# Stack of self-attention, cross-attention and feed-forward layers over eight batches

A Trainium2 kernel in raw Bass, and a series of changes to it. Each change is traced through the code, then its result is given.

The kernel runs seven attention stages and three feed-forward blocks on eight batches, with `x` held in SBUF throughout. Every engine walks the same list of schedule events and issues only its own share of each, inside hardware loops where a segment has more than one trip. The PE fills PSUM banks; ScalarE and the DVE drain them, the DVE adds the residuals, and the Pool normalises the softmax, shares with the DVE the split of weights and context into high and low float32r parts, and builds the masks. The SP engine issues the DMAs. Explicit semaphores order the engines, with wait counts computed from the stage, batch, unit and loop variable `p`.

## The kernel

This version passes the check below. Parts that the changes do not touch are left out, as marked.

~~~python
from collections import namedtuple
from contextlib import ExitStack
import numpy as np
import concourse.bass as bass
from concourse import mybir
B, T, C = 8, 112, 256
S2, E = 375, 192
SP = S2 + 1
KM = S2 // 3
H = 16
PAIR = 2 * T
NPAIR = B // 2
CHUNK = 4 * T
EPS = 1e-5
MASKED = -1e38
LAG_T, LAG_A = 2, 3
NP_, WQ = 4, 512
Stage = namedtuple("Stage", "i self_ small ln res q k v o items loop_items end_items qscale escale nscale")
def make_stages():
    W = 1024
    L0s = dict(i=0, self_=True, small=False, ln=0, res=0, q=(0, 0, W), k=(1, 0, W), v=(2, 0, W), o=(3, 0, C),
               loop_items=((5, 4), (6, 5)), end_items=((4, 0), (7, 1)), qscale=0.125, escale=1.0, nscale=1.0)
# ... lines 23 to 35 left out
FF = namedtuple("FF", "value gate out ln res bias act early late")
FFS = {
# ... lines 38 to 41 left out
FIRST_ITEMS = ((0, 0), (1, 1), (2, 2), (3, 3))
N_LN = 10
Ev = namedtuple("Ev", "kind st a b par batch n seg prev", defaults=(None,) * 7)
def affine(c0, c1=0):
    return (c0, c1)
def at(c, p, plus=0):
    return c[0] + plus + c[1] * p if c[1] else c[0] + plus
DONE_KINDS = {"q": "q_lo", "k": "k_lo", "v": "v_ready", "wo": "x_ready", "ff2": "x_ready", "lnt": "hT_ready",
              "ffg": "gelu_ready", "ffa": "hid_ready"}
class Shape:
    def __init__(self, st):
        self.G = 4 if st.self_ else 1
        self.NU = H // self.G
        self.HPT = 4 if st.small else 2
        self.NT = H // self.HPT
        self.M = 32 if st.small else 64
        self.keys = T if st.self_ else S2
        self.KT = 1 if st.self_ else 3
        self.krows = T if st.self_ else KM
        self.VH = H * self.M // 512
        self.NV = self.VH * self.KT
        self.NO = 1 if st.small else 2
def build_schedule():
# ... lines 65 to 74 left out
    def kv_pieces(st, tb, tp, with_k, with_q):
        sh = shapes[st.i]
        qs = [Ev("q", st, a=t, batch=tp) for t in range(sh.NT)] if with_q else []
        ks = [Ev("k", st, a=t, batch=tp if st.self_ else tb) for t in range(sh.NT)] if with_k else []
        vs = [Ev("v", st, a=hf, b=m, batch=tb) for hf in range(sh.VH) for m in range(sh.KT)]
        return qs, ks, vs
# ... lines 81 to 146 left out
    def prologue(st):
        qs, ks, vs = kv_pieces(st, affine(0), affine(0), True, True)
        zero = [Ev("zero", st, batch=affine(0))] if st.small and st.self_ else []
        return zero + [e for pair in zip(qs, ks) for e in pair] + vs
# ... lines 151 to 201 left out
    for p0, p1, events in segs:
# ... lines 203 to 228 left out
        for k in made:
            made[k] += made_here[k] * (p1 - p0)
    return stages, shapes, base, segments, item_done
ITEM_OF = {
    0: dict(q=0, k=1, v=2, o=3), 1: dict(q=4, k=5, v=6, o=7), 2: dict(q=11, k=12, v=13, o=14),
    3: dict(q=15, k=16, v=17, o=18), 4: dict(q=22, k=23, v=24, o=25), 5: dict(q=26, k=26, v=27, o=27),
    6: dict(q=28, k=29, v=29, o=28),
}
FF_ITEMS = {1: (8, 9, 10), 3: (19, 20, 21), 6: (None, 30, 31)}
def program(nc, x_in, ctxT, wts, lnp, bo, bff, bsm, mask_s, mask_x, out):
    F32, F32R, I32, U8 = mybir.dt.float32, mybir.dt.float32r, mybir.dt.int32, mybir.dt.uint8
    ACT, ALU, AX = mybir.ActivationFunctionType, mybir.AluOpType, mybir.AxisListType
    stages, shapes, base, segments, item_done = build_schedule()
    with ExitStack() as ctx:
        def sb(name, shape, dt=F32):
            return ctx.enter_context(nc.sbuf_tensor(name, shape, dt))
        def sem(name):
            return ctx.enter_context(nc.semaphore(name))
        x = sb("x", [T, B, C])
        hT_hi, hT_lo = sb("hT_hi", [128, 2, B * T], F32R), sb("hT_lo", [128, 2, B * T], F32R)
        W = sb("W", [128, 6, 2, 2048], F32R)
        wraw = sb("wraw", [128, 2, WQ])
        KS = sb("KS", [128, H, SP], F32R)
        V = sb("V", [128, 3, 1024])
        QH, QL = sb("QH", [128, H, PAIR], F32R), sb("QL", [128, H, PAIR], F32R)
        AOT_hi, AOT_lo = sb("AOT_hi", [128, 8, T], F32R), sb("AOT_lo", [128, 8, T], F32R)
        P = sb("P", [128, NP_, CHUNK])
        PT = sb("PT", [128, 2, CHUNK])
        src = sb("src", [128, 3 * SP], F32R)
        craw = V[:, 2, 0:2 * SP].rearrange("p (k n) -> p k n", k=2)
        cst = sb("cst", [128, 3, SP])
        hn = sb("hn", [T, 2, C])
        tmp, full = sb("tmp", [T, C]), sb("full", [128, 2, T])
        bo_b = sb("bo_b", [T, 2, C])
        mask_words = sb("mask_words", [T, 2, SP // 4], I32)
        maskf = cst[0:T, 0:2, :]
        causal = sb("causal", [T, T])
        ident = sb("ident", [128, 128])
        lnp_sb, bff_sb, bsm_sb = sb("lnp_sb", [128, N_LN, 2, 2]), sb("bff_sb", [128, 40]), sb("bsm_sb", [128, 6, 4])
        nmax, rawmax = sb("nmax", [T, NP_, 4]), sb("rawmax", [T, 4])
        rsum, rinv = sb("rsum", [T, NP_, 4]), sb("rinv", [T, NP_, 4])
        bn6, mv = sb("bn6", [T, 6]), sb("mv", [T, 2, 2])
        ve, rstd, mhalf = sb("ve", [T, 2]), sb("rstd", [T, 2]), sb("mhalf", [T, 1])
        ctx_split = nc.dram_tensor("ctx_split", [B, 128, 3 * SP], F32).ap()
        def bank(name):
            return ctx.enter_context(nc.psum_tensor(name, [128, 512], F32))
# ... lines 275 to 315 left out
        block = ctx.enter_context(nc.Block())
        def unit(e, p, u=None):
            sh = shapes[e.st.i]
            u = e.a if u is None else u
            return at(affine(base["u"][e.st.i] + e.par * sh.NU + u, 2 * sh.NU), p)
        def unit_ring(e, u=None):
            return (e.a if u is None else u) % 4
        def of_batch(e, p, per):
            return at(affine(per * e.batch[0], per * e.batch[1]), p)
        def k_tiles_before(e, p):
            sh = shapes[e.st.i]
            step = sh.NT if e.st.self_ else 2 * sh.NT
            off = 0 if e.st.self_ else e.par * sh.NT
            return at(affine(base["k"][e.st.i] + off, step), p)
        def wait(eng, s, n):
            if type(n) is int and n <= 0:
                return
            eng.wait_ge(s, n)
        def wait_apart(eng, s, n):
            if type(n) is not int:
                n = eng.to_reg(n)
            elif n <= 0:
                return
            eng.wait_ge(const_ready, 1)
            eng.wait_ge(s, n)
        def made_by(e):
# ... lines 342 to 353 left out
        def bank_of(e):
            return e.n[0] % 2
        def walk(eng, emit):
            for p0, p1, events in segments:
                if p1 - p0 > 1:
                    with eng.Fori(p0, p1) as p:
                        for e in events:
                            emit(e, p)
                else:
                    for e in events:
                        emit(e, p0)
        def w_view(slot, hl, col, n):
            return W[:, slot, hl, col:col + n]
        def hidden(buf):
            return buf[:, :, :].rearrange("p h n -> p (h n)")[:, 0:8 * CHUNK].rearrange("p (t n) -> p t n", t=8)
        def k_rewritable(e, p):
            st = e.st
            sh = shapes[st.i]
            if e.batch[1] == 0:
                return base["u"][st.i]
            last_unit = (e.a * sh.HPT + sh.HPT - 1) // sh.G
            if e.kind == "q" or st.self_:
                return at(affine(base["u"][st.i] + (2 * e.batch[0] - 1) * sh.NU + last_unit + 1, 2 * sh.NU), p)
            return at(affine(base["u"][st.i] + (e.batch[0] - 1) * sh.NU + last_unit + 1, 2 * sh.NU), p)
        def ff_before(st):
            done = [FFS[i].res for i in FFS if i < st.i]
            return 8 * (max(done) + 1) if done else 0
        def gelu_buf(i):
            return P[:, :, :].rearrange("p a n -> p (a n)")[:, i * CHUNK:(i + 1) * CHUNK]
        @block.sync
        def _(sp):
            sp.dma_start(lnp_sb[:, :, :, :], lnp).then_inc(consts_in, 16)
            sp.dma_start(bff_sb[:, :], bff).then_inc(consts_in, 16)
            sp.dma_start(bsm_sb[:, :, :], bsm).then_inc(consts_in, 16)
            sp.dma_start(x[:, :, :], x_in).then_inc(x_in_sem, 16)
            for i in range(2):
                sp.dma_start(bo_b[:, i, :], bo[i:i + 1, :].broadcast_to([T, C])).then_inc(bo_in, 16)
            def emit(e, p):
                st = e.st
                if e.kind == "w":
                    buf = e.n[0] % 2
                    if e.n[1] or e.n[0] > 1:
                        wait_apart(sp, w_lo, at(e.n, p, -1))
                    col = at(affine(e.batch[0] * WQ, e.batch[1] * WQ), p)
                    sp.dma_start(wraw[:, buf, :], wts[e.a, :, bass.ds(col, WQ)]).then_inc(wraw_in[buf], 16)
                elif e.kind == "src":
                    wait_apart(sp, v_ready, base["v"][st.i] + of_batch(e, p, shapes[st.i].NV))
                    sh = shapes[st.i]
                    if st.self_:
                        wait_apart(sp, hT_ready, 8 * st.ln + of_batch(e, p, 1) + 1)
                        sv = src[:, 0:4 * T].bitcast(F32).rearrange("p (a k t) -> p a k t", a=2, k=2)
                        tok = of_batch(e, p, T)
                        sp.dma_start(sv[:, 0, :, :], hT_hi[:, :, bass.ds(tok, T)].bitcast(F32)).then_inc(src_in, 16)
                        sp.dma_start(sv[:, 1, :, :], hT_lo[:, :, bass.ds(tok, T)].bitcast(F32)).then_inc(src_in, 16)
                    else:
                        wait_apart(sp, k_lo, base["k"][st.i] + of_batch(e, p, sh.NT))
                        sp.wait_ge(ctx_out, 16 * (B - 1) if st.i == 1 and e.batch == affine(0) else 16 * B)
                        n = 3 * SP // 2
                        for h in range(2):
                            sp.dma_start(src[:, h * n:(h + 1) * n].bitcast(F32),
                                         ctx_split[bass.ds(of_batch(e, p, 1), 1), :, h * n:(h + 1) * n]
                                         .rearrange("a p n -> (a p) n")).then_inc(src_in, 16)
                elif e.kind == "mask":
                    words = shapes[st.i].keys // 4 if st.self_ else SP // 4
                    wait_apart(sp, maxed, unit(e, p, -shapes[st.i].NU))
                    msrc = mask_s if st.self_ else mask_x
                    sp.dma_start(mask_words[:, e.par, 0:words],
                                 msrc[bass.ds(of_batch(e, p, 1), 1), :].broadcast_to([T, words])).then_inc(mask_in[e.par], 16)
                elif e.kind == "ctx":
                    b = of_batch(e, p, 1)
                    wait_apart(sp, ctx_lo, b)
                    wait_apart(sp, ctx_lo2, b)
                    sp.dma_start(craw[:, :, :], ctxT[:, bass.ds(b, 1), :, :].rearrange("p b k t -> p (b k) t")).then_inc(craw_in, 16)
                    wait_apart(sp, ctx_lo, b + 1)
                    wait_apart(sp, ctx_lo2, b + 1)
                    sp.dma_start(ctx_split[bass.ds(b, 1), :, :].rearrange("a p n -> (a p) n"),
                                 cst[:, :, :].rearrange("p a n -> p (a n)")).then_inc(ctx_out, 16)
                if e.kind == "ff2" and st.i == 6:
                    sp.wait_ge(x_ready, 8 * e.a + e.batch[0] + 1)
                    b = e.batch[0]
                    sp.dma_start(out[:, b, :], x[:, b, :]).then_inc(out_done, 16)
                if e.kind == "bo":
                    sp.wait_ge(x_ready, 8 * (e.a - 1))
                    sp.dma_start(bo_b[:, e.a % 2, :], bo[e.a:e.a + 1, :].broadcast_to([T, C])).then_inc(bo_in, 16)
            walk(sp, emit)
            sp.wait_ge(out_done, 16 * B)
        @block.tensor
        def _(pe):
            def mm(o, l, r, first, last):
                return nc.tensor.matmul(o, l, r, start=first, stop=last)
            def accumulate(o, passes):
                for i, (l, r) in enumerate(passes):
                    ins = mm(o, l, r, i == 0, i == len(passes) - 1)
                return ins
            done = {"q_lo": q_lo, "k_lo": k_lo, "v_ready": v_ready, "x_ready": x_ready, "hT_ready": hT_ready,
                    "gelu_ready": gelu_ready, "hid_ready": hid_ready}
            def piece_start(e, p):
                if e.prev is None:
                    return
                if type(e.prev) is dict:
                    for name, n in e.prev.items():
                        if n != affine(0):
                            wait(pe, done[name], at(n, p))
                    return
                name, n = made_by(e.prev)
                wait(pe, done[name], at(n, p))
            seen = set()
            def weights_ready(item):
                if item not in seen:
                    seen.add(item)
                    pe.wait_ge(w_lo, item_done[item])
            pe.wait_ge(const_ready, 1)
            def emit(e, p):
                st = e.st
                sh = shapes[st.i]
                if e.kind in ("q", "k") and (e.kind == "q" or st.self_):
                    role = st.q if e.kind == "q" else st.k
                    weights_ready(ITEM_OF[st.i][e.kind])
                    tok = of_batch(e, p, PAIR)
                    wait(pe, hT_ready, 8 * st.ln + of_batch(e, p, 2) + 2)
                    piece_start(e, p)
                    slot, col, ks = role
# ... lines 476 to 482 left out
                elif e.kind == "k":
                    weights_ready(ITEM_OF[st.i]["k"])
                    pe.wait_ge(src_in, 32 * 8 * st.i + of_batch(e, p, 32) + 32)
                    piece_start(e, p)
                    slot, col, ks = st.k
# ... lines 488 to 492 left out
                elif e.kind == "v":
                    weights_ready(ITEM_OF[st.i]["v"])
                    pe.wait_ge(src_in, 32 * 8 * st.i + of_batch(e, p, 32) + 32)
                    piece_start(e, p)
                    slot, col, ks = st.v
# ... lines 498 to 507 left out
                elif e.kind == "scores":
                    U = unit(e, p)
                    tile = (e.a * sh.G + sh.G - 1) // sh.HPT
                    if (e.a * sh.G) % sh.HPT == 0:
                        wait(pe, q_lo, at(affine(base["q"][st.i] + tile + 1, sh.NT), p))
                        wait(pe, k_lo, k_tiles_before(e, p) + tile + 1)
                    wait(pe, exped, U - 1)
                    for g in range(sh.G):
                        h = e.a * sh.G + g
# ... lines 517 to 525 left out
                        ins = accumulate(o, passes)
                    ins.then_inc(scored, 1)
                elif e.kind == "trans":
                    U = unit(e, p)
                    wait(pe, normed, U + 1)
                    wait(pe, pt_ready, U - 1)
                    for i in range(sh.G * sh.KT):
                        lhsT = P[0:T, unit_ring(e), i * sh.krows:(i + 1) * sh.krows]
                        ins = nc.tensor.transpose(pT[e.a % 2][0:sh.krows, i * T:(i + 1) * T], lhsT, ident[0:T, 0:T])
                    ins.then_inc(transposed, 1)
                elif e.kind == "av":
                    U = unit(e, p)
# ... lines 538 to 540 left out
                    if e.a % per == 0:
                        A = at(affine(base["a"][st.i] + e.par * sh.NO + o, 2 * sh.NO), p)
                        wait(pe, ao_lo, A - 1)
                        pe.wait_ge(v_ready, at(affine(base["v"][st.i] + e.par * sh.NV + (o + 1) * sh.KT * sh.VH // sh.NO, 2 * sh.NV), p))
                    ob = pO[o if sh.NO == 2 else e.par]
# ... lines 546 to 566 left out
                elif e.kind == "lnt":
                    wait(pe, ln_h, 8 * e.a + of_batch(e, p, 1) + 1)
                    piece_start(e, p)
                    for k in range(2):
# ... lines 571 to 600 left out
        def _(act):
            act.wait_ge(consts_in, 48)
            def emit(e, p):
# ... lines 604 to 606 left out
                if e.kind == "q":
                    act.wait_ge(pieces, at(e.n, p, 1))
                    wait(act, scored, k_rewritable(e, p))
                    if e.batch[1] == 0:
                        wait(act, x_ready, ff_before(st))
                    if st.small:
                        act.wait_ge(q_zero, 3)
# ... lines 614 to 622 left out
                elif e.kind == "k":
                    n = PAIR if st.self_ else SP
                    act.wait_ge(pieces, at(e.n, p, 1))
                    wait(act, scored, k_rewritable(e, p))
                    if e.batch[1] == 0:
                        wait(act, x_ready, ff_before(st))
                    if st.small:
                        act.activation(KS[:, e.a, 0:n], g[:, 0:n], ACT.Identity,
# ... lines 631 to 634 left out
                elif e.kind == "v":
                    act.wait_ge(pieces, at(e.n, p, 1))
                    if e.batch[1] == 0:
                        wait(act, attended, base["u"][st.i])
                        if st.i == 1:
                            act.wait_ge(ctx_lo2, B)
                            act.wait_ge(ctx_lo, B)
                    else:
                        per = sh.NU // sh.VH
                        back = 2 if st.self_ else 1
                        c = affine(base["u"][st.i] + (e.batch[0] - back) * sh.NU + (e.a + 1) * per, 2 * sh.NU)
                        wait(act, attended, at(c, p))
                    slot = (e.batch[0] % 2) if st.self_ else e.b
                    act.activation(V[0:sh.krows, slot, e.a * 512:(e.a + 1) * 512], g[0:sh.krows, :], ACT.Copy).then_inc(v_ready, 1)
                elif e.kind == "scores":
                    U = unit(e, p)
                    act.wait_ge(maxed, U + 1)
                    if not st.small:
                        wait(act, transposed, U - NP_ + 1)
                    for i in range(sh.G):
                        n = sh.keys
# ... lines 656 to 660 left out
                elif e.kind == "trans":
                    U = unit(e, p)
                    act.wait_ge(transposed, U + 1)
                    wait(act, attended, U - 1)
                    n = sh.G * sh.KT * T
                    act.activation(PT[0:sh.krows, e.a % 2, 0:n], pT[e.a % 2][0:sh.krows, 0:n], ACT.Copy).then_inc(pt_ready, 1)
                elif e.kind == "ao":
                    per = sh.NU // sh.NO
                    act.wait_ge(attended, unit(e, p, (e.a + 1) * per - 1) + 1)
                    wait(act, x_ready, 8 * st.res + of_batch(e, p, 1))
                    ob = pO[e.a if sh.NO == 2 else e.par]
                    if st.small:
# ... lines 673 to 685 left out
                elif e.kind == "ffg":
                    ff = FFS[st.i]
                    N = 16 * sorted(FFS).index(st.i) + 8 * e.b + e.a
                    act.wait_ge(pieces, at(e.n, p, 1))
                    col = ff.bias + e.a + (8 if ff.value is not None else 0)
                    if ff.value is not None:
                        wait(act, hid_ready, N - 1 if N % 16 > 1 else N - N % 16)
                        o = gelu_buf(N % 2)
                        if N % 16 < 2:
                            act.wait_ge(transposed, base["u"][st.i + 1])
                    else:
                        wait(act, hid_lo, N - 1)
                        o = PT[:, N % 2, :]
                        if N % 16 < 2:
# ... lines 700 to 704 left out
        def _(dve):
            dve.wait_ge(consts_in, 48)
            dve.wait_ge(const_ready, 1)
            def split_w(e, p):
                buf = e.n[0] % 2
                dve.wait_ge(wraw_in[buf], at(affine(16 * (e.n[0] // 2 + 1), 16 * (e.n[1] // 2)), p))
                wait(dve, pieces, at(e.seg, p))
                col = at(affine(e.batch[0] * WQ, e.batch[1] * WQ), p)
                dve.tensor_copy(W[:, e.b, 0, bass.ds(col, WQ)], wraw[:, buf, :]).then_inc(w_hi, 1)
            def layer_norm(e, p, group):
                n = 8 * group + of_batch(e, p, 1)
                xb = x[:, bass.ds(of_batch(e, p, 1), 1), :].rearrange("p a n -> p (a n)")
                if group:
                    wait_apart(dve, x_ready, n - 7)
                dve.bn_stats(bn6[:, :], xb).then_inc(ln_stats, 1)
                wait_apart(dve, ln_stats, n + 1)
                dve.bn_aggr(mv[:, e.par, :], bn6[:, :]).then_inc(ln_mv, 1)
            def residual(e, p, ps):
                r = 8 * e.a + of_batch(e, p, 1)
                xb = x[:, bass.ds(of_batch(e, p, 1), 1), :].rearrange("p a n -> p (a n)")
                dve.wait_ge(bo_in, 16 * (e.a + 1) if e.a else 32)
                wait(dve, x_ready, r)
                dve.tensor_tensor(tmp[0:T, :], ps, bo_b[:, e.a % 2, :], ALU.add).then_inc(res_tmp, 1)
                dve.wait_ge(res_tmp, r + 1)
                dve.tensor_tensor(xb, xb, tmp[0:T, :], ALU.add).then_inc(x_ready, 1)
            def emit(e, p):
                st = e.st
                sh = shapes[st.i]
                isp = e.n is not None and e.kind != "w"
                g = pG[bank_of(e)] if isp else None
                if e.kind == "w":
                    split_w(e, p)
                elif e.kind == "ln0":
                    if e.batch[0] == 0:
                        dve.wait_ge(x_in_sem, 16)
                    layer_norm(e, p, 0)
                elif e.kind == "q":
                    Q = at(affine(base["q"][st.i] + sh.NT * e.batch[0] + e.a, sh.NT * e.batch[1]), p)
# ... lines 743 to 750 left out
                    else:
                        D = at(affine(base["q"][st.i] + sh.NT * e.batch[0] + e.a, sh.NT * e.batch[1]), p)
# ... lines 753 to 760 left out
                elif e.kind == "k":
                    n = PAIR if st.self_ else SP
                    K = at(affine(base["k"][st.i] + sh.NT * e.batch[0] + e.a, sh.NT * e.batch[1]), p)
                    dve.wait_ge(k_hi, K + 1)
                    if st.small:
                        dve.scalar_tensor_tensor(KS[:, 4 + e.a, 0:n], g[:, 0:n], bsm_sb[:, 1 if st.self_ else 4, e.a:e.a + 1],
                                                 KS[:, e.a, 0:n].bitcast(F32), ALU.add, ALU.subtract).then_inc(k_lo, 1)
                    else:
                        dve.tensor_tensor(KS[64:128, 2 * e.a, 0:n], g[0:64, 0:n], KS[0:64, 2 * e.a, 0:n].bitcast(F32), ALU.subtract)
                        dve.tensor_tensor(KS[0:64, 2 * e.a + 1, 0:n], g[64:128, 0:n], KS[64:128, 2 * e.a + 1, 0:n].bitcast(F32),
                                          ALU.subtract).then_inc(k_lo, 1)
                elif e.kind == "scores":
                    U = unit(e, p)
                    r = unit_ring(e)
                    (wait_apart if st.small else wait)(dve, scored, U + 1)
                    ps = pS[e.a % 2][0:T, 0:sh.G * sh.keys]
                    if not st.small:
                        if sh.G > 1:
                            ps = ps.rearrange("p (g n) -> p g n", g=sh.G)
                        dve.tensor_reduce(nmax[:, r, 0:sh.G], ps, AX.X, ALU.max, negate=True).then_inc(maxed, 1)
                    else:
                        i = U - base["u"][5]
                        if e.a == 0:
                            wait_apart(dve, mask_ready, at(affine(base["m"][st.i] + e.par + 1, 2), p))
                        wait_apart(dve, transposed, U - NP_ + 1)
                        wait_apart(dve, maxed, U)
                        po = P[0:T, r, 0:sh.G * sh.keys]
                        if st.self_:
                            po = po.rearrange("p (g n) -> p g n", g=4)
                            mk = maskf[:, e.par:e.par + 1, 0:T].broadcast_to([T, 4, T])
                            dve.tensor_tensor(po, ps.rearrange("p (g n) -> p g n", g=4), mk, ALU.add).then_inc(masked, 1)
                            dve.wait_ge(masked, i + 1)
                            dve.tensor_reduce(rawmax[:, 0:4], po, AX.X, ALU.max).then_inc(rawmaxed, 1)
# ... lines 794 to 796 left out
                        dve.wait_ge(rawmaxed, i + 1)
                        dve.tensor_scalar(nmax[:, r, 0:sh.G], rawmax[:, 0:sh.G], -st.escale, None, ALU.mult).then_inc(maxed, 1)
                elif e.kind == "norm":
                    U = unit(e, p)
                    dve.wait_ge(exped, U + 1)
                    r = unit_ring(e)
                    dve.reciprocal(rinv[:, r, 0:sh.G], rsum[:, r, 0:sh.G]).then_inc(recip, 1)
                elif e.kind == "ao":
                    A = at(affine(base["a"][st.i] + e.par * sh.NO + e.a, 2 * sh.NO), p)
# ... lines 806 to 820 left out
                elif e.kind == "ctx":
                    b = of_batch(e, p, 1)
                    dve.wait_ge(ctx_hi, b + 1)
                    dve.tensor_tensor(cst[64:128, 2, :].bitcast(F32R), craw[64:128, 1, :], cst[64:128, 2, :],
                                      ALU.subtract).then_inc(ctx_lo2, 1)
                elif e.kind == "lnt":
                    n = 8 * e.a + of_batch(e, p, 1)
                    xb = x[:, bass.ds(of_batch(e, p, 1), 1), :].rearrange("p a n -> p (a n)")
                    dve.wait_ge(ln_rstd, n + 1)
                    dve.tensor_scalar(hn[:, e.par, :], xb, mv[:, e.par, 0:1], rstd[:, e.par:e.par + 1],
                                      ALU.subtract, ALU.mult).then_inc(ln_h, 1)
                    dve.wait_ge(hT_hi_ready, n + 1)
                    for k in range(2):
# ... lines 834 to 838 left out
                    dve.tensor_tensor(hT_lo[:, :, bass.ds(tok, T)], full[:, :, :], hT_hi[:, :, bass.ds(tok, T)].bitcast(F32),
                                      ALU.subtract).then_inc(hT_ready, 1)
                elif e.kind in ("ffg", "ffa"):
                    ff = FFS[st.i]
# ... lines 843 to 845 left out
                    N = 16 * k + 8 * e.b + e.a
                    dve.wait_ge(gelu_ready, N + 1)
                    if ff.value is not None:
# ... lines 849 to 852 left out
                        dve.scalar_tensor_tensor(PT[:, N % 2, :], g[:, 0:CHUNK], bff_sb[:, col:col + 1], gelu_buf(N % 2),
                                                 ALU.add, ALU.mult).then_inc(hid_ready, 1)
                        dve.wait_ge(hid_ready, N + 1)
                    if e.b == 0 and e.a == 0:
                        dve.wait_ge(scored, base["u"][st.i + 1])
                    if e.b == 1 and e.a == 0:
                        dve.wait_ge(x_ready, 8 * ff.res + 4)
                    hid = PT[:, N % 2, :]
                    dve.tensor_copy(hidden(KS)[:, e.a, :], hid).then_inc(hid_hi, 1)
                    dve.wait_ge(hid_hi, N + 1)
                    dve.tensor_tensor(hidden(QH)[:, e.a, :], hid, hidden(KS)[:, e.a, :].bitcast(F32), ALU.subtract).then_inc(hid_lo, 1)
            walk(dve, emit)
        @block.gpsimd
        def _(pool):
# ... lines 867 to 872 left out
            pool.affine_select(out=ident[:, :], in_=ident[:, :], compare_op=ALU.not_equal, fill=1.0,
                               base=0, pattern=[[-1, 128]], channel_multiplier=1).then_inc(const_ready, 1)
            pool.wait_ge(ident0, 4)
            pool.memset(QL[:, :, :].bitcast(F32), 0.0).then_inc(q_zero, 1)
            def rstd_of(e, p, group):
                n = 8 * group + of_batch(e, p, 1)
                wait_apart(pool, ln_mv, n + 1)
                pool.tensor_scalar(ve[:, e.par:e.par + 1], mv[:, e.par, 1:2], EPS, None, ALU.add).then_inc(ln_ve, 1)
                pool.wait_ge(ln_ve, n + 1)
                pool.tensor_tensor(rstd[:, e.par:e.par + 1], ve[:, e.par:e.par + 1], mhalf[:, :], ALU.pow).then_inc(ln_rstd, 1)
            def emit(e, p):
                st = e.st
                sh = shapes[st.i]
                if e.kind == "zero":
                    pool.wait_ge(scored, base["u"][st.i])
                    pool.memset(QH[:, :, :].bitcast(F32), 0.0).then_inc(q_zero, 1)
                    pool.memset(QL[:, :, :].bitcast(F32), 0.0).then_inc(q_zero, 1)
                elif e.kind == "w":
                    wait_apart(pool, w_hi, at(e.n, p, 1))
                    buf = e.n[0] % 2
                    col = at(affine(e.batch[0] * WQ, e.batch[1] * WQ), p)
                    pool.tensor_tensor(W[:, e.b, 1, bass.ds(col, WQ)], wraw[:, buf, :],
                                       W[:, e.b, 0, bass.ds(col, WQ)].bitcast(F32), ALU.subtract).then_inc(w_lo, 1)
                elif e.kind == "norm":
                    U = unit(e, p)
                    r = unit_ring(e)
                    wait_apart(pool, recip, U + 1)
                    for i in range(sh.G):
                        n = sh.keys
                        o = P[0:T, r, i * n:(i + 1) * n]
                        ins = pool.tensor_scalar(o, o, rinv[:, r, i:i + 1], st.nscale, ALU.mult, ALU.mult)
                    ins.then_inc(normed, 1)
                elif e.kind == "ln0":
                    rstd_of(e, p, 0)
                elif e.kind in ("wo", "ff2") and e.a < N_LN - 1:
                    rstd_of(e, p, e.a + 1)
                elif e.kind == "ctx":
                    b = of_batch(e, p, 1)
                    wait_apart(pool, craw_in, 16 * b + 16)
                    wait_apart(pool, ctx_out, 16 * b)
                    for i in range(2):
                        ins = pool.tensor_scalar(cst[:, 2 * i, :].bitcast(F32R), craw[:, i, :], 1.0, 1.0, ALU.mult, ALU.mult)
                    ins.then_inc(ctx_hi, 1)
                    wait_apart(pool, ctx_hi, b + 1)
                    pool.tensor_tensor(cst[:, 1, :].bitcast(F32R), craw[:, 0, :], cst[:, 0, :], ALU.subtract).then_inc(ctx_lo, 1)
                elif e.kind == "mask":
                    m = at(affine(base["m"][st.i] + e.par, 2), p)
                    keys = sh.keys
                    wait_apart(pool, mask_in[e.par], at(affine(8 * base["m"][st.i] + 16, 16), p))
                    wait_apart(pool, maxed, unit(e, p, -sh.NU))
                    mf = maskf[:, e.par, 0:keys]
                    ins = pool.tensor_scalar(mf, mask_words[:, e.par, :].bitcast(U8)[:, 0:keys], MASKED, 1.0, ALU.mult, ALU.mult).then_inc(mask_f, 1)
                    wait_apart(pool, mask_f, m + 1)
                    if st.self_:
                        pool.tensor_tensor(mf, mf, causal[:, :], ALU.add).then_inc(mask_ready, 1)
                    else:
                        pool.tensor_scalar(mf, mf, 1.0, 1.0, ALU.mult, ALU.mult).then_inc(mask_ready, 1)
            walk(pool, emit)
def pack_weights(g):
    def k256(w):
        return w.reshape(2, 128, 1024).transpose(1, 0, 2).reshape(128, 2048)
    def k192(w):
        return np.concatenate([w[:128], np.concatenate([w[128:], w[128:]], 0)], 1)
    def o1024(w):
        return w.reshape(8, 128, 256).transpose(1, 0, 2).reshape(128, 2048)
    def pad_heads(w):
        k = w.shape[0]
        return np.concatenate([w.reshape(k, 16, 16), np.zeros((k, 16, 16), w.dtype)], 2).reshape(k, 512)
    def pad_rows(w):
        return np.concatenate([w.reshape(16, 16, 256), np.zeros((16, 16, 256), w.dtype)], 1).reshape(4, 128, 256) \
            .transpose(1, 0, 2).reshape(128, 1024)
    def tiles(w):
        return w.reshape(2, 128, w.shape[1]).transpose(1, 0, 2).reshape(128, 2 * w.shape[1])
    L0, L1, L2, L3 = ("L%d_xattn_" % i for i in range(4))
    qkv = g[L3 + "qkv_w"]
    items = [k256(g[L0 + "Wq1"]), k256(g[L0 + "Wk1"]), k256(g[L0 + "Wv1"]), o1024(g[L0 + "Wo1"]),
             k256(g[L0 + "Wq2"]), k192(g[L0 + "Wk2"]), k192(g[L0 + "Wv2"]), o1024(g[L0 + "Wo2"]),
             k256(g[L0 + "Wp"][:, :1024]), k256(g[L0 + "Wp"][:, 1024:]), o1024(g[L0 + "Wf"]),
             k256(g[L1 + "wq1"]), k256(g[L1 + "wk1"]), k256(g[L1 + "wv1"]), o1024(g[L1 + "wo1"]),
             k256(g[L1 + "wq2"]), k192(g[L1 + "wk2"]), k192(g[L1 + "wv2"]), o1024(g[L1 + "wo2"]),
             k256(g[L1 + "w_ff1"][:, :1024]), k256(g[L1 + "w_ff1"][:, 1024:]), o1024(g[L1 + "w_ff2"]),
             k256(g[L2 + "Wq"]), k192(g[L2 + "Wk"]), k192(g[L2 + "Wv"]), o1024(g[L2 + "Wo"]),
             k256(np.concatenate([pad_heads(qkv[:, :256]), pad_heads(qkv[:, 256:512])], 1)),
             np.concatenate([tiles(pad_heads(qkv[:, 512:])), pad_rows(g[L3 + "proj_w"])], 1),
             np.concatenate([tiles(pad_heads(g[L3 + "q_w"])), pad_rows(g[L3 + "out_w"])], 1),
             np.concatenate([k192(pad_heads(g[L3 + "k_w"])), k192(pad_heads(g[L3 + "v_w"]))], 1),
             k256(g[L3 + "mlp1_w"]), o1024(g[L3 + "mlp2_w"])]
    return np.stack(items)
def kernel(**inputs):
    import concourse.bacc as bacc
    from concourse.bass_utils import run_bass_kernel_spmd
    g = {k: np.asarray(v) for k, v in inputs.items()}
    L0, L1, L2, L3 = ("L%d_xattn_" % i for i in range(4))
    def cols(v):
        return v.reshape(-1, 128).T
    def small(v):
        return cols(np.concatenate([v.reshape(16, 16), np.zeros((16, 16), v.dtype)], 1).reshape(512))
    def words(m):
        m = np.ascontiguousarray(m).view(np.uint8)
        return np.concatenate([m, np.zeros((B, -m.shape[1] % 4), np.uint8)], 1).view(np.int32)
    norms = [(L0 + "g1", L0 + "b1"), (L0 + "g2", L0 + "b2"), (L0 + "g3", L0 + "b3"),
             (L1 + "ln1_g", L1 + "ln1_b"), (L1 + "ln2_g", L1 + "ln2_b"), (L1 + "ln3_g", L1 + "ln3_b"),
             (L2 + "gamma", L2 + "beta"), (L3 + "ln1_w", L3 + "ln1_b"), (L3 + "ln2_w", L3 + "ln2_b"), (L3 + "ln3_w", L3 + "ln3_b")]
    lnp = np.stack([np.stack([cols(g[a]), cols(g[b])]) for a, b in norms]).transpose(2, 0, 1, 3)
    bo = np.stack([g[n] for n in (L0 + "bo1", L0 + "bo2", L0 + "bf", L1 + "bo1", L1 + "bo2", L1 + "b_ff2", L2 + "bo",
                                  L3 + "proj_b", L3 + "out_b", L3 + "mlp2_b")])
    bff = np.concatenate([cols(g[L0 + "bp"]), cols(g[L1 + "b_ff1"]), cols(g[L3 + "mlp1_b"])], 1)
    qkv_b = g[L3 + "qkv_b"]
    bsm = np.stack([small(v) for v in (qkv_b[:256], qkv_b[256:512], qkv_b[512:], g[L3 + "q_b"], g[L3 + "k_b"], g[L3 + "v_b"])], 1)
    c = g["ctx_768"]
    c = np.concatenate([c, np.zeros((B, SP - S2, E), c.dtype)], 1).transpose(2, 0, 1)
    ctxT = np.stack([c[:128], np.concatenate([c[128:], c[128:]], 0)], 2)
    arrays = {
        "x_in": g["x"].transpose(1, 0, 2), "ctxT": ctxT, "wts": pack_weights(g), "lnp": lnp, "bo": bo, "bff": bff,
        "bsm": bsm, "mask_s": words(g["mask_BxS_bf0"]), "mask_x": words(g["mask_BxS2_bf0"]),
    }
    arrays = {k: np.ascontiguousarray(v) for k, v in arrays.items()}
    nc = bacc.Bacc("TRN2", target_bir_lowering=False, num_devices=1, dynamic_dma_scratch_size=1024)
    aps = [nc.dram_tensor(k, v.shape, mybir.dt.from_np(v.dtype), kind="ExternalInput").ap() for k, v in arrays.items()]
    out = nc.dram_tensor("out", (T, B, C), mybir.dt.float32, kind="ExternalOutput").ap()
    program(nc, *aps, out)
    r = run_bass_kernel_spmd(nc, [arrays], core_ids=[0])
    return np.ascontiguousarray(r.results[0]["out"].transpose(1, 0, 2))
~~~

## The check

Each version is built for the chip and then run in the instruction-level simulator with its race detector on. The run must end, and the outputs must be finite and agree with the reference within bounds. A version can fail by a data race (a PSUM bank conflict among them), a semaphore race, a deadlock, NaN or inf, wrong values, a read of memory that it has not written, or a refusal by the build. The simulator fills memory that was never written with NaN and refuses most reads of bytes that still belong to an earlier tile.

## Change 1, to the kernel above

This one passes the check and is taken as given; some later changes start from it.

~~~diff
--- before.py
+++ after.py
@@ -781,7 +781,7 @@
                     else:
                         i = U - base["u"][5]
                         if e.a == 0:
-                            wait_apart(dve, mask_ready, at(affine(base["m"][st.i] + e.par + 1, 2), p))
+                            dve.wait_ge(mask_ready, at(affine(base["m"][st.i] + e.par + 1, 2), p))
                         wait_apart(dve, transposed, U - NP_ + 1)
                         wait_apart(dve, maxed, U)
                         po = P[0:T, r, 0:sh.G * sh.keys]
~~~

## Change 2, on top of change 1

~~~diff
--- before.py
+++ after.py
@@ -236,7 +236,7 @@
 }
 FF_ITEMS = {1: (8, 9, 10), 3: (19, 20, 21), 6: (None, 30, 31)}
 def program(nc, x_in, ctxT, wts, lnp, bo, bff, bsm, mask_s, mask_x, out):
-    F32, F32R, I32, U8 = mybir.dt.float32, mybir.dt.float32r, mybir.dt.int32, mybir.dt.uint8
+    F32, F32R, U8 = mybir.dt.float32, mybir.dt.float32r, mybir.dt.uint8
     ACT, ALU, AX = mybir.ActivationFunctionType, mybir.AluOpType, mybir.AxisListType
     stages, shapes, base, segments, item_done = build_schedule()
     with ExitStack() as ctx:
@@ -260,7 +260,7 @@
         hn = sb("hn", [T, 2, C])
         tmp, full = sb("tmp", [T, C]), sb("full", [128, 2, T])
         bo_b = sb("bo_b", [T, 2, C])
-        mask_words = sb("mask_words", [T, 2, SP // 4], I32)
+        mu8 = sb("mu8", [T, 2, SP], U8)
         maskf = cst[0:T, 0:2, :]
         causal = sb("causal", [T, T])
         ident = sb("ident", [128, 128])
@@ -414,11 +414,11 @@
                                          ctx_split[bass.ds(of_batch(e, p, 1), 1), :, h * n:(h + 1) * n]
                                          .rearrange("a p n -> (a p) n")).then_inc(src_in, 16)
                 elif e.kind == "mask":
-                    words = shapes[st.i].keys // 4 if st.self_ else SP // 4
+                    keys = shapes[st.i].keys
                     wait_apart(sp, maxed, unit(e, p, -shapes[st.i].NU))
                     msrc = mask_s if st.self_ else mask_x
-                    sp.dma_start(mask_words[:, e.par, 0:words],
-                                 msrc[bass.ds(of_batch(e, p, 1), 1), :].broadcast_to([T, words])).then_inc(mask_in[e.par], 16)
+                    sp.dma_start(mu8[:, e.par, 0:keys],
+                                 msrc[bass.ds(of_batch(e, p, 1), 1), :].broadcast_to([T, keys])).then_inc(mask_in[e.par], 16)
                 elif e.kind == "ctx":
                     b = of_batch(e, p, 1)
                     wait_apart(sp, ctx_lo, b)
@@ -888,7 +888,8 @@
                     pool.memset(QH[:, :, :].bitcast(F32), 0.0).then_inc(q_zero, 1)
                     pool.memset(QL[:, :, :].bitcast(F32), 0.0).then_inc(q_zero, 1)
                 elif e.kind == "w":
-                    wait_apart(pool, w_hi, at(e.n, p, 1))
+                    pool.wait_ge(const_ready, 1)
+                    pool.wait_ge(w_hi, at(e.n, p, 1))
                     buf = e.n[0] % 2
                     col = at(affine(e.batch[0] * WQ, e.batch[1] * WQ), p)
                     pool.tensor_tensor(W[:, e.b, 1, bass.ds(col, WQ)], wraw[:, buf, :],
@@ -896,7 +897,8 @@
                 elif e.kind == "norm":
                     U = unit(e, p)
                     r = unit_ring(e)
-                    wait_apart(pool, recip, U + 1)
+                    pool.wait_ge(const_ready, 1)
+                    pool.wait_ge(recip, U + 1)
                     for i in range(sh.G):
                         n = sh.keys
                         o = P[0:T, r, i * n:(i + 1) * n]
@@ -908,21 +910,27 @@
                     rstd_of(e, p, e.a + 1)
                 elif e.kind == "ctx":
                     b = of_batch(e, p, 1)
-                    wait_apart(pool, craw_in, 16 * b + 16)
-                    wait_apart(pool, ctx_out, 16 * b)
+                    pool.wait_ge(const_ready, 1)
+                    pool.wait_ge(craw_in, 16 * b + 16)
+                    wait(pool, ctx_out, 16 * b)
                     for i in range(2):
-                        ins = pool.tensor_scalar(cst[:, 2 * i, :].bitcast(F32R), craw[:, i, :], 1.0, 1.0, ALU.mult, ALU.mult)
+                        ins = pool.tensor_scalar(cst[:, 2 * i, :], craw[:, i, :], 1.0, 1.0, ALU.mult, ALU.mult)
                     ins.then_inc(ctx_hi, 1)
-                    wait_apart(pool, ctx_hi, b + 1)
-                    pool.tensor_tensor(cst[:, 1, :].bitcast(F32R), craw[:, 0, :], cst[:, 0, :], ALU.subtract).then_inc(ctx_lo, 1)
+                    pool.wait_ge(const_ready, 1)
+                    pool.wait_ge(ctx_hi, b + 1)
+                    pool.tensor_tensor(cst[:, 1, :], craw[:, 0, :], cst[:, 0, :].bitcast(F32), ALU.subtract)
+                    pool.tensor_tensor(cst[64:128, 2, :], craw[64:128, 1, :], cst[64:128, 2, :].bitcast(F32),
+                                       ALU.subtract).then_inc(ctx_lo, 1)
                 elif e.kind == "mask":
                     m = at(affine(base["m"][st.i] + e.par, 2), p)
                     keys = sh.keys
-                    wait_apart(pool, mask_in[e.par], at(affine(8 * base["m"][st.i] + 16, 16), p))
-                    wait_apart(pool, maxed, unit(e, p, -sh.NU))
+                    pool.wait_ge(const_ready, 1)
+                    pool.wait_ge(mask_in[e.par], at(affine(8 * base["m"][st.i] + 16, 16), p))
+                    pool.wait_ge(maxed, unit(e, p, -sh.NU))
                     mf = maskf[:, e.par, 0:keys]
-                    ins = pool.tensor_scalar(mf, mask_words[:, e.par, :].bitcast(U8)[:, 0:keys], MASKED, 1.0, ALU.mult, ALU.mult).then_inc(mask_f, 1)
-                    wait_apart(pool, mask_f, m + 1)
+                    ins = pool.tensor_scalar(mf, mu8[:, e.par, 0:keys], MASKED, 1.0, ALU.mult, ALU.mult).then_inc(mask_f, 1)
+                    pool.wait_ge(const_ready, 1)
+                    pool.wait_ge(mask_f, m + 1)
                     if st.self_:
                         pool.tensor_tensor(mf, mf, causal[:, :], ALU.add).then_inc(mask_ready, 1)
                     else:
@@ -967,9 +975,6 @@
         return v.reshape(-1, 128).T
     def small(v):
         return cols(np.concatenate([v.reshape(16, 16), np.zeros((16, 16), v.dtype)], 1).reshape(512))
-    def words(m):
-        m = np.ascontiguousarray(m).view(np.uint8)
-        return np.concatenate([m, np.zeros((B, -m.shape[1] % 4), np.uint8)], 1).view(np.int32)
     norms = [(L0 + "g1", L0 + "b1"), (L0 + "g2", L0 + "b2"), (L0 + "g3", L0 + "b3"),
              (L1 + "ln1_g", L1 + "ln1_b"), (L1 + "ln2_g", L1 + "ln2_b"), (L1 + "ln3_g", L1 + "ln3_b"),
              (L2 + "gamma", L2 + "beta"), (L3 + "ln1_w", L3 + "ln1_b"), (L3 + "ln2_w", L3 + "ln2_b"), (L3 + "ln3_w", L3 + "ln3_b")]
@@ -984,7 +989,7 @@
     ctxT = np.stack([c[:128], np.concatenate([c[128:], c[128:]], 0)], 2)
     arrays = {
         "x_in": g["x"].transpose(1, 0, 2), "ctxT": ctxT, "wts": pack_weights(g), "lnp": lnp, "bo": bo, "bff": bff,
-        "bsm": bsm, "mask_s": words(g["mask_BxS_bf0"]), "mask_x": words(g["mask_BxS2_bf0"]),
+        "bsm": bsm, "mask_s": g["mask_BxS_bf0"].view(np.uint8), "mask_x": g["mask_BxS2_bf0"].view(np.uint8),
     }
     arrays = {k: np.ascontiguousarray(v) for k, v in arrays.items()}
     nc = bacc.Bacc("TRN2", target_bir_lowering=False, num_devices=1, dynamic_dma_scratch_size=1024)
~~~

Masks are loaded as bytes into `mu8`, several Pool `wait_apart` calls are written out or become `wait`, and the Pool's `ctx` branch drops its `F32R` bitcasts and gains a subtraction on `cst[64:128, 2, :]`. Two things are to be checked: whether the high parts in `cst` are rounded to float32r, and whether `cst[64:128, 2, :]` is reduced exactly once, ordered against the DVE's `ctx` branch.

`cst` comes from `sb("cst", [128, 3, SP])`, so it is F32. Without `.bitcast(F32R)` on the output, multiplying by 1.0 copies `craw` unrounded, and `craw` minus that copy leaves 0 as the low part. This bears on precision; it orders nothing.

For batch 0 the Pool and the DVE both wait for `ctx_hi` at 1, and both then subtract into `cst[64:128, 2, :]`. No line orders one against the other, so those bytes are reduced twice by racing engines.

A further fault lies within the Pool's queue. The subtraction into `cst[:, 1, :]` spans partitions 0 to 127, and core 4 reads 64 to 79. The next one starts at partition 64; core k serves partitions 16k to 16k + 15 of each instruction, and counted from that start core 0 reads 64 to 79. The first carries no increment and no wait separates them. The Trainium skill's GPSIMD page gives that share of a core, and says consecutive Pool instructions are no barrier between cores. Two cores can thus read the same partitions together. This is met first, since it needs only the second subtraction to issue, wherever the DVE stands.

Verdict: it fails with a data race.

Result: the version failed with a data race.

~~~text
RaceCondition: Serialization hazard (Pool instruction with Q7 core 4 reading SBUF partitions 64-79 then Pool instruction with Q7 core 0 reading SBUF partitions 64-79): the earlier instruction is Pool instruction #66 and engine Pool is only synchronized with Pool instructions through #65 when the current instruction issues; two Q7 cores both reading, or both writing, the same 16 SBUF partitions at the same time can corrupt data and hang the Pool engine (seen on trn2 hardware). Make the Pool engine wait for the earlier instruction's completion before it issues the current one.
Earlier instruction:
I-23108 :  PL TensorTensor wait:S[ctx_hi]>=1 out=[dt.float32@cst_set+376:[[1128, 128], [1, 376]]] in=[dt.float32@V_set+2048:[[3072, 128], [1, 376]], dt.float32@cst_set:[[1128, 128], [1, 376]]] op=AluOpType.subtract 
Current instruction:
[cut]
~~~

## Change 3, to the kernel above

~~~diff
--- before.py
+++ after.py
@@ -714,19 +714,18 @@
             def layer_norm(e, p, group):
                 n = 8 * group + of_batch(e, p, 1)
                 xb = x[:, bass.ds(of_batch(e, p, 1), 1), :].rearrange("p a n -> p (a n)")
-                if group:
-                    wait_apart(dve, x_ready, n - 7)
+                dve.wait_ge(const_ready, 1)
                 dve.bn_stats(bn6[:, :], xb).then_inc(ln_stats, 1)
-                wait_apart(dve, ln_stats, n + 1)
+                dve.wait_ge(ln_stats, n + 1)
                 dve.bn_aggr(mv[:, e.par, :], bn6[:, :]).then_inc(ln_mv, 1)
             def residual(e, p, ps):
                 r = 8 * e.a + of_batch(e, p, 1)
                 xb = x[:, bass.ds(of_batch(e, p, 1), 1), :].rearrange("p a n -> p (a n)")
                 dve.wait_ge(bo_in, 16 * (e.a + 1) if e.a else 32)
-                wait(dve, x_ready, r)
                 dve.tensor_tensor(tmp[0:T, :], ps, bo_b[:, e.a % 2, :], ALU.add).then_inc(res_tmp, 1)
                 dve.wait_ge(res_tmp, r + 1)
                 dve.tensor_tensor(xb, xb, tmp[0:T, :], ALU.add).then_inc(x_ready, 1)
+                dve.wait_ge(x_ready, r + 1)
             def emit(e, p):
                 st = e.st
                 sh = shapes[st.i]
~~~

The `x_ready` waits before `bn_stats` in `layer_norm` and at the start of `residual` are removed, `residual` ends with a wait for its own `x_ready` increment, and the `ln_stats` wait becomes plain. Two things are to be checked: whether `bn_stats` reads `x` only after the residual add has landed, and whether each add has finished reading `tmp` before the next residual overwrites it.

The only printed line that raises `x_ready` is the add in `residual`, on the DVE. The removed wait in `layer_norm` asked for `n - 7`, which is 8 × (group − 1) + batch + 1, the count after the matching residual. A DVE stopped there could issue no later residual, so the matching one already stood ahead on its queue. That residual now ends with `dve.wait_ge(x_ready, r + 1)`, the same count, so the queue reaches `bn_stats` only after the add. The Trainium skill's PSUM page says an increment attached to an engine instruction fires on completion. `bn_aggr` still waits for `ln_stats` at `n + 1`.

`tmp` is one buffer. Residual `r` writes it, waits for `res_tmp`, and reads it in the add, which is increment `r + 1` of `x_ready`. The closing wait holds the queue for exactly that increment. Residual 72 waits for 73 before residual 73 writes `tmp`, so the last group, `e.a` = 9, is covered without any `layer_norm`. The wait depends on the DVE's own earlier add alone and cannot lock.

Verdict: it passes the check.

Result: the version passed the check.

## Change 4, to the kernel above

~~~diff
--- before.py
+++ after.py
@@ -723,7 +723,6 @@
                 r = 8 * e.a + of_batch(e, p, 1)
                 xb = x[:, bass.ds(of_batch(e, p, 1), 1), :].rearrange("p a n -> p (a n)")
                 dve.wait_ge(bo_in, 16 * (e.a + 1) if e.a else 32)
-                wait(dve, x_ready, r)
                 dve.tensor_tensor(tmp[0:T, :], ps, bo_b[:, e.a % 2, :], ALU.add).then_inc(res_tmp, 1)
                 dve.wait_ge(res_tmp, r + 1)
                 dve.tensor_tensor(xb, xb, tmp[0:T, :], ALU.add).then_inc(x_ready, 1)
~~~

The DVE's wait on `x_ready` for count `r`, which preceded the write of `tmp` in `residual`, is removed. Two things are to be checked: whether the previous residual's add has finished reading `tmp` before `tmp` is rewritten, in every group including the last, and whether the earlier write of the same batch of `x` is complete before `xb` is read again.

`tmp` is a single `[T, C]` buffer. Residual `r` writes it, waits for `res_tmp` at `r + 1`, and reads it in the add that raises `x_ready`. The next call of `residual` now opens only with a wait on `bo_in`, which counts DMAs. For `e.a` up to 8, `layer_norm` for group `e.a + 1` stands in between and waits for `x_ready` at `n - 7`, which is `r + 1`. `N_LN` is 10 and groups end at 9, as the Pool's `e.a < N_LN - 1` shows, so nothing of the kind follows a residual with `e.a` = 9.

There, residual 72 issues its add. Residual 73 passes `bo_in` at 160 and writes `tmp`. `res_tmp` at 73 proves that residual 72 wrote `tmp`, not that its add has read it. The Trainium skill's VectorE page calls the gap between two ops start-to-start and no data-visibility fence.

The previous write of the same batch of `x` is residual `r - 8`. `layer_norm` of group `e.a` waited for `n - 7`, here `r - 7`, so that write is complete. The unordered overwrite is on `tmp`, in the last group.

Verdict: it fails with a data race.

Result: the version failed with a data race.

~~~text
RaceCondition: Single-core race (core 0)
WRITE(tmp) without proper synchronization with prior op READ(tmp) which is DVE instruction #3722, but this WRITE is only synchronized with DVE instructions through #3721.
Prior Instruction I-22847 : DVE TensorTensor wait:S[res_tmp]>=73 out=[dt.float32@x_set:[[2048, 112], [1, 256]]] in=[dt.float32@x_set:[[2048, 112], [1, 256]], dt.float32@tmp_set:[[256, 112], [1, 256]]] op=AluOpType.add  update:S[x_ready]++1
Current Instruction I-22850 : DVE TensorTensor wait:S[bo_in]>=160 out=[dt.float32@tmp_set:[[256, 112], [1, 256]]] in=[dt.float32@pG1_set:[[512, 112], [1, 256]], dt.float32@bo_b_set+256:[[512, 112], [1, 256]]] op=AluOpType.add  update:S[res_tmp]++1
~~~

## Change 5, on top of change 1

~~~diff
--- before.py
+++ after.py
@@ -236,7 +236,7 @@
 }
 FF_ITEMS = {1: (8, 9, 10), 3: (19, 20, 21), 6: (None, 30, 31)}
 def program(nc, x_in, ctxT, wts, lnp, bo, bff, bsm, mask_s, mask_x, out):
-    F32, F32R, I32, U8 = mybir.dt.float32, mybir.dt.float32r, mybir.dt.int32, mybir.dt.uint8
+    F32, F32R, U8 = mybir.dt.float32, mybir.dt.float32r, mybir.dt.uint8
     ACT, ALU, AX = mybir.ActivationFunctionType, mybir.AluOpType, mybir.AxisListType
     stages, shapes, base, segments, item_done = build_schedule()
     with ExitStack() as ctx:
@@ -260,7 +260,7 @@
         hn = sb("hn", [T, 2, C])
         tmp, full = sb("tmp", [T, C]), sb("full", [128, 2, T])
         bo_b = sb("bo_b", [T, 2, C])
-        mask_words = sb("mask_words", [T, 2, SP // 4], I32)
+        mu8 = sb("mu8", [T, 2, SP], U8)
         maskf = cst[0:T, 0:2, :]
         causal = sb("causal", [T, T])
         ident = sb("ident", [128, 128])
@@ -414,11 +414,11 @@
                                          ctx_split[bass.ds(of_batch(e, p, 1), 1), :, h * n:(h + 1) * n]
                                          .rearrange("a p n -> (a p) n")).then_inc(src_in, 16)
                 elif e.kind == "mask":
-                    words = shapes[st.i].keys // 4 if st.self_ else SP // 4
+                    keys = shapes[st.i].keys
                     wait_apart(sp, maxed, unit(e, p, -shapes[st.i].NU))
                     msrc = mask_s if st.self_ else mask_x
-                    sp.dma_start(mask_words[:, e.par, 0:words],
-                                 msrc[bass.ds(of_batch(e, p, 1), 1), :].broadcast_to([T, words])).then_inc(mask_in[e.par], 16)
+                    sp.dma_start(mu8[:, e.par, 0:keys],
+                                 msrc[bass.ds(of_batch(e, p, 1), 1), :].broadcast_to([T, keys])).then_inc(mask_in[e.par], 16)
                 elif e.kind == "ctx":
                     b = of_batch(e, p, 1)
                     wait_apart(sp, ctx_lo, b)
@@ -723,7 +723,6 @@
                 r = 8 * e.a + of_batch(e, p, 1)
                 xb = x[:, bass.ds(of_batch(e, p, 1), 1), :].rearrange("p a n -> p (a n)")
                 dve.wait_ge(bo_in, 16 * (e.a + 1) if e.a else 32)
-                wait(dve, x_ready, r)
                 dve.tensor_tensor(tmp[0:T, :], ps, bo_b[:, e.a % 2, :], ALU.add).then_inc(res_tmp, 1)
                 dve.wait_ge(res_tmp, r + 1)
                 dve.tensor_tensor(xb, xb, tmp[0:T, :], ALU.add).then_inc(x_ready, 1)
@@ -772,7 +771,7 @@
                 elif e.kind == "scores":
                     U = unit(e, p)
                     r = unit_ring(e)
-                    (wait_apart if st.small else wait)(dve, scored, U + 1)
+                    dve.wait_ge(scored, U + 1)
                     ps = pS[e.a % 2][0:T, 0:sh.G * sh.keys]
                     if not st.small:
                         if sh.G > 1:
@@ -909,7 +908,7 @@
                 elif e.kind == "ctx":
                     b = of_batch(e, p, 1)
                     wait_apart(pool, craw_in, 16 * b + 16)
-                    wait_apart(pool, ctx_out, 16 * b)
+                    wait(pool, ctx_out, 16 * b)
                     for i in range(2):
                         ins = pool.tensor_scalar(cst[:, 2 * i, :].bitcast(F32R), craw[:, i, :], 1.0, 1.0, ALU.mult, ALU.mult)
                     ins.then_inc(ctx_hi, 1)
@@ -919,9 +918,9 @@
                     m = at(affine(base["m"][st.i] + e.par, 2), p)
                     keys = sh.keys
                     wait_apart(pool, mask_in[e.par], at(affine(8 * base["m"][st.i] + 16, 16), p))
-                    wait_apart(pool, maxed, unit(e, p, -sh.NU))
+                    pool.wait_ge(maxed, unit(e, p, -sh.NU))
                     mf = maskf[:, e.par, 0:keys]
-                    ins = pool.tensor_scalar(mf, mask_words[:, e.par, :].bitcast(U8)[:, 0:keys], MASKED, 1.0, ALU.mult, ALU.mult).then_inc(mask_f, 1)
+                    ins = pool.tensor_scalar(mf, mu8[:, e.par, 0:keys], MASKED, 1.0, ALU.mult, ALU.mult).then_inc(mask_f, 1)
                     wait_apart(pool, mask_f, m + 1)
                     if st.self_:
                         pool.tensor_tensor(mf, mf, causal[:, :], ALU.add).then_inc(mask_ready, 1)
@@ -967,9 +966,6 @@
         return v.reshape(-1, 128).T
     def small(v):
         return cols(np.concatenate([v.reshape(16, 16), np.zeros((16, 16), v.dtype)], 1).reshape(512))
-    def words(m):
-        m = np.ascontiguousarray(m).view(np.uint8)
-        return np.concatenate([m, np.zeros((B, -m.shape[1] % 4), np.uint8)], 1).view(np.int32)
     norms = [(L0 + "g1", L0 + "b1"), (L0 + "g2", L0 + "b2"), (L0 + "g3", L0 + "b3"),
              (L1 + "ln1_g", L1 + "ln1_b"), (L1 + "ln2_g", L1 + "ln2_b"), (L1 + "ln3_g", L1 + "ln3_b"),
              (L2 + "gamma", L2 + "beta"), (L3 + "ln1_w", L3 + "ln1_b"), (L3 + "ln2_w", L3 + "ln2_b"), (L3 + "ln3_w", L3 + "ln3_b")]
@@ -984,7 +980,7 @@
     ctxT = np.stack([c[:128], np.concatenate([c[128:], c[128:]], 0)], 2)
     arrays = {
         "x_in": g["x"].transpose(1, 0, 2), "ctxT": ctxT, "wts": pack_weights(g), "lnp": lnp, "bo": bo, "bff": bff,
-        "bsm": bsm, "mask_s": words(g["mask_BxS_bf0"]), "mask_x": words(g["mask_BxS2_bf0"]),
+        "bsm": bsm, "mask_s": g["mask_BxS_bf0"].view(np.uint8), "mask_x": g["mask_BxS2_bf0"].view(np.uint8),
     }
     arrays = {k: np.ascontiguousarray(v) for k, v in arrays.items()}
     nc = bacc.Bacc("TRN2", target_bir_lowering=False, num_devices=1, dynamic_dma_scratch_size=1024)
~~~

Masks are loaded as bytes into `mu8` instead of words, the `x_ready` wait in `residual` is removed, and the waits on `scored`, `ctx_out` and one on `maxed` become plain. Two things are to be checked: whether every byte of `mu8` that the Pool reads comes from the intended mask row, and whether the previous residual's read of `tmp` is ordered before the next write.

The DMA fills `mu8[:, e.par, 0:keys]` from one row of `msrc`, broadcast to 112 partitions: 112 bytes for self-attention, 375 of the 376 for cross-attention. The Pool reads the same `0:keys` after `mask_in[e.par]` has grown by 16 for that mask, 16 more per trip. Before refilling a half within a stage, the SP engine waits for `maxed` at `unit(e, p, -shapes[st.i].NU)`, the end of the batch two earlier that used it. Every byte read belongs to the intended row.

`tmp` has one slot. In `residual` the first `tensor_tensor` writes it and the second reads it, raising `x_ready`. The removed line made the DVE wait for `r` such adds before writing again. Up to `e.a` = 8, `layer_norm` for group `e.a + 1` still waits for `n - 7`, equal to `r + 1`. With `e.a` = 9 there is no group 10, since `N_LN` is 10.

So residual 72 issues its add, and residual 73 meets in `residual` only `bo_in` at 160, a DMA count, before writing `tmp`. Queue order is issue order, not completion. The write is unordered against the read.

Verdict: it fails with a data race.

Result: the version failed with a data race.

~~~text
RaceCondition: Single-core race (core 0)
WRITE(tmp) without proper synchronization with prior op READ(tmp) which is DVE instruction #3722, but this WRITE is only synchronized with DVE instructions through #3721.
Prior Instruction I-22751 : DVE TensorTensor wait:S[res_tmp]>=73 out=[dt.float32@x_set:[[2048, 112], [1, 256]]] in=[dt.float32@x_set:[[2048, 112], [1, 256]], dt.float32@tmp_set:[[256, 112], [1, 256]]] op=AluOpType.add  update:S[x_ready]++1
Current Instruction I-22754 : DVE TensorTensor wait:S[bo_in]>=160 out=[dt.float32@tmp_set:[[256, 112], [1, 256]]] in=[dt.float32@pG1_set:[[512, 112], [1, 256]], dt.float32@bo_b_set+256:[[512, 112], [1, 256]]] op=AluOpType.add  update:S[res_tmp]++1
~~~

## Change 6, on top of change 3

~~~diff
--- before.py
+++ after.py
@@ -236,7 +236,7 @@
 }
 FF_ITEMS = {1: (8, 9, 10), 3: (19, 20, 21), 6: (None, 30, 31)}
 def program(nc, x_in, ctxT, wts, lnp, bo, bff, bsm, mask_s, mask_x, out):
-    F32, F32R, I32, U8 = mybir.dt.float32, mybir.dt.float32r, mybir.dt.int32, mybir.dt.uint8
+    F32, F32R, U8 = mybir.dt.float32, mybir.dt.float32r, mybir.dt.uint8
     ACT, ALU, AX = mybir.ActivationFunctionType, mybir.AluOpType, mybir.AxisListType
     stages, shapes, base, segments, item_done = build_schedule()
     with ExitStack() as ctx:
@@ -260,7 +260,7 @@
         hn = sb("hn", [T, 2, C])
         tmp, full = sb("tmp", [T, C]), sb("full", [128, 2, T])
         bo_b = sb("bo_b", [T, 2, C])
-        mask_words = sb("mask_words", [T, 2, SP // 4], I32)
+        mu8 = sb("mu8", [T, 2, SP], U8)
         maskf = cst[0:T, 0:2, :]
         causal = sb("causal", [T, T])
         ident = sb("ident", [128, 128])
@@ -414,11 +414,11 @@
                                          ctx_split[bass.ds(of_batch(e, p, 1), 1), :, h * n:(h + 1) * n]
                                          .rearrange("a p n -> (a p) n")).then_inc(src_in, 16)
                 elif e.kind == "mask":
-                    words = shapes[st.i].keys // 4 if st.self_ else SP // 4
+                    keys = shapes[st.i].keys
                     wait_apart(sp, maxed, unit(e, p, -shapes[st.i].NU))
                     msrc = mask_s if st.self_ else mask_x
-                    sp.dma_start(mask_words[:, e.par, 0:words],
-                                 msrc[bass.ds(of_batch(e, p, 1), 1), :].broadcast_to([T, words])).then_inc(mask_in[e.par], 16)
+                    sp.dma_start(mu8[:, e.par, 0:keys],
+                                 msrc[bass.ds(of_batch(e, p, 1), 1), :].broadcast_to([T, keys])).then_inc(mask_in[e.par], 16)
                 elif e.kind == "ctx":
                     b = of_batch(e, p, 1)
                     wait_apart(sp, ctx_lo, b)
@@ -714,8 +714,11 @@
             def layer_norm(e, p, group):
                 n = 8 * group + of_batch(e, p, 1)
                 xb = x[:, bass.ds(of_batch(e, p, 1), 1), :].rearrange("p a n -> p (a n)")
+                if group:
+                    dve.wait_ge(const_ready, 1)
+                    dve.wait_ge(x_ready, n - 7)
+                dve.bn_stats(bn6[:, :], xb).then_inc(ln_stats, 1)
                 dve.wait_ge(const_ready, 1)
-                dve.bn_stats(bn6[:, :], xb).then_inc(ln_stats, 1)
                 dve.wait_ge(ln_stats, n + 1)
                 dve.bn_aggr(mv[:, e.par, :], bn6[:, :]).then_inc(ln_mv, 1)
             def residual(e, p, ps):
@@ -725,7 +728,6 @@
                 dve.tensor_tensor(tmp[0:T, :], ps, bo_b[:, e.a % 2, :], ALU.add).then_inc(res_tmp, 1)
                 dve.wait_ge(res_tmp, r + 1)
                 dve.tensor_tensor(xb, xb, tmp[0:T, :], ALU.add).then_inc(x_ready, 1)
-                dve.wait_ge(x_ready, r + 1)
             def emit(e, p):
                 st = e.st
                 sh = shapes[st.i]
@@ -771,7 +773,9 @@
                 elif e.kind == "scores":
                     U = unit(e, p)
                     r = unit_ring(e)
-                    (wait_apart if st.small else wait)(dve, scored, U + 1)
+                    if st.small:
+                        dve.wait_ge(const_ready, 1)
+                    dve.wait_ge(scored, U + 1)
                     ps = pS[e.a % 2][0:T, 0:sh.G * sh.keys]
                     if not st.small:
                         if sh.G > 1:
@@ -780,7 +784,7 @@
                     else:
                         i = U - base["u"][5]
                         if e.a == 0:
-                            wait_apart(dve, mask_ready, at(affine(base["m"][st.i] + e.par + 1, 2), p))
+                            dve.wait_ge(mask_ready, at(affine(base["m"][st.i] + e.par + 1, 2), p))
                         wait_apart(dve, transposed, U - NP_ + 1)
                         wait_apart(dve, maxed, U)
                         po = P[0:T, r, 0:sh.G * sh.keys]
@@ -920,7 +924,7 @@
                     wait_apart(pool, mask_in[e.par], at(affine(8 * base["m"][st.i] + 16, 16), p))
                     wait_apart(pool, maxed, unit(e, p, -sh.NU))
                     mf = maskf[:, e.par, 0:keys]
-                    ins = pool.tensor_scalar(mf, mask_words[:, e.par, :].bitcast(U8)[:, 0:keys], MASKED, 1.0, ALU.mult, ALU.mult).then_inc(mask_f, 1)
+                    ins = pool.tensor_scalar(mf, mu8[:, e.par, 0:keys], MASKED, 1.0, ALU.mult, ALU.mult).then_inc(mask_f, 1)
                     wait_apart(pool, mask_f, m + 1)
                     if st.self_:
                         pool.tensor_tensor(mf, mf, causal[:, :], ALU.add).then_inc(mask_ready, 1)
@@ -966,9 +970,6 @@
         return v.reshape(-1, 128).T
     def small(v):
         return cols(np.concatenate([v.reshape(16, 16), np.zeros((16, 16), v.dtype)], 1).reshape(512))
-    def words(m):
-        m = np.ascontiguousarray(m).view(np.uint8)
-        return np.concatenate([m, np.zeros((B, -m.shape[1] % 4), np.uint8)], 1).view(np.int32)
     norms = [(L0 + "g1", L0 + "b1"), (L0 + "g2", L0 + "b2"), (L0 + "g3", L0 + "b3"),
              (L1 + "ln1_g", L1 + "ln1_b"), (L1 + "ln2_g", L1 + "ln2_b"), (L1 + "ln3_g", L1 + "ln3_b"),
              (L2 + "gamma", L2 + "beta"), (L3 + "ln1_w", L3 + "ln1_b"), (L3 + "ln2_w", L3 + "ln2_b"), (L3 + "ln3_w", L3 + "ln3_b")]
@@ -983,7 +984,7 @@
     ctxT = np.stack([c[:128], np.concatenate([c[128:], c[128:]], 0)], 2)
     arrays = {
         "x_in": g["x"].transpose(1, 0, 2), "ctxT": ctxT, "wts": pack_weights(g), "lnp": lnp, "bo": bo, "bff": bff,
-        "bsm": bsm, "mask_s": words(g["mask_BxS_bf0"]), "mask_x": words(g["mask_BxS2_bf0"]),
+        "bsm": bsm, "mask_s": g["mask_BxS_bf0"].view(np.uint8), "mask_x": g["mask_BxS2_bf0"].view(np.uint8),
     }
     arrays = {k: np.ascontiguousarray(v) for k, v in arrays.items()}
     nc = bacc.Bacc("TRN2", target_bir_lowering=False, num_devices=1, dynamic_dma_scratch_size=1024)
~~~

Masks are loaded as bytes into `mu8`, `layer_norm` regains its `x_ready` wait, `residual` loses its trailing `x_ready` wait, and the `scored` and `mask_ready` waits are rewritten. Two things are to be checked: whether `bn_stats` reads `x` only after the matching residual add has landed, and whether successive residuals, including those with no `layer_norm` between them, are ordered on `tmp`.

For group 1 and above, `layer_norm` waits for `x_ready` at `n - 7`. With `n` = 8 × group + batch this is 8 × (group − 1) + batch + 1, the value that the add of the preceding group and same batch produces. `bn_stats` follows that wait on the DVE's queue, so it reads a finished `x`. Group 0 reads the loaded `x`, behind `dve.wait_ge(x_in_sem, 16)`.

`tmp` is one buffer shared by all 80 residuals. Each writes it, waits for `res_tmp` at `r + 1`, and reads it in the add that raises `x_ready`. In the version it starts from, the closing wait for `r + 1` followed that add; here it is gone, and no wait on `x_ready` opens `residual`. Where `e.a` is 0 to 8, the wait in `layer_norm` for group `e.a + 1` is that same `r + 1`. `N_LN` is 10, so `e.a` = 9 has no following group.

Residual 72 issues its add, residual 73 passes `bo_in` at 160, and `tmp` is written. `res_tmp` at 73 reports residual 72's write of `tmp`, not its add. The read by its add is unordered against the overwrite.

Verdict: it fails with a data race.

Result: the version failed with a data race.

~~~text
RaceCondition: Single-core race (core 0)
WRITE(tmp) without proper synchronization with prior op READ(tmp) which is DVE instruction #3722, but this WRITE is only synchronized with DVE instructions through #3721.
Prior Instruction I-22831 : DVE TensorTensor wait:S[res_tmp]>=73 out=[dt.float32@x_set:[[2048, 112], [1, 256]]] in=[dt.float32@x_set:[[2048, 112], [1, 256]], dt.float32@tmp_set:[[256, 112], [1, 256]]] op=AluOpType.add  update:S[x_ready]++1
Current Instruction I-22834 : DVE TensorTensor wait:S[bo_in]>=160 out=[dt.float32@tmp_set:[[256, 112], [1, 256]]] in=[dt.float32@pG1_set:[[512, 112], [1, 256]], dt.float32@bo_b_set+256:[[512, 112], [1, 256]]] op=AluOpType.add  update:S[res_tmp]++1
~~~
